# A change to a kernel

A Trainium2 kernel in Tile. Each change is traced through the code before it is run; then its result is given, and at the end why.

## The kernel

This version passes the check below. Parts that the changes do not touch are left out, as marked.

~~~python
from contextlib import ExitStack
import concourse.bass as bass
import concourse.tile as tile
from concourse import mybir
from concourse.bass import ds
from concourse.masks import make_identity
from concourse._compat import with_exitstack
F32 = mybir.dt.float32
I32 = mybir.dt.int32
AF = mybir.ActivationFunctionType
OP = mybir.AluOpType
AX = mybir.AxisListType
PSUM = bass.MemoryType.PSUM
DRAM = bass.MemoryType.DRAM
P = 128
EPS = 1e-5
OOB = 65536.0
def bcast_rows(ap, n):
    return bass.AP(tensor=ap.tensor, offset=ap.offset, ap=[[0, P], [1, n]])
@with_exitstack
def gnn_moe_kernel(ctx: ExitStack, tc: tile.TileContext, x, src, dst, wlT, b_l, wrT, gamma, beta,
                   wg1, bg1, wg2, bg2, w1, b1, g1T, be1T, w2, b2, g2T, be2T, w3, b3, out):
    nc = tc.nc
    N, D = x.shape
    NE = src.shape[0]
    E, _, H = w1.shape
    GH = wg1.shape[1]
    KD = D // P
    KH = H // P
    NT = -(-N // P)
    NP = NT * P
    BK = 32
    BL = -(-NE // (P * BK))
    NC = BK * BL
    TRASH = NP
    ROWS = TRASH + P
    W = D + 1
    KS = 18
    TG = P // KS
    NG = -(-NT // TG)
    LEN = NC + KS + 1
    assert D == 512 and H == 256 and N < OOB and ROWS < OOB and LEN * P < 1 << 24
    def rows(t):
        return min(P, N - t * P)
    const = ctx.enter_context(tc.tile_pool(name="const", bufs=1))
    dram = ctx.enter_context(tc.tile_pool(name="dram", bufs=1, space=DRAM))
    xn_d = dram.tile([NP, D], F32, name="xn_d")
    agg_d = dram.tile([ROWS, W], F32, name="agg_d")
    d_d = dram.tile([NP, D], F32, name="d_d")
    src_p = dram.tile([LEN, P], I32, name="src_p")
    dst_p = dram.tile([LEN, P], I32, name="dst_p")
    NQ = -(-NT // 7)
    ends = [-(-NT * q // NQ) for q in range(NQ + 1)]
    groups = [list(range(ends[q], ends[q + 1])) for q in range(NQ)]
    GMAX = max(len(g) for g in groups)
    SLOTS = (2 * N + E * (P - 1)) // P
    upto = [min(N, ends[q + 1] * P) for q in range(NQ)]
    done = [max(0, -(-(2 * n - E * (P - 1)) // P)) for n in upto[:-1]] + [SLOTS]
    RW = D + 16
    assert 1 + E <= RW - D
    xs_d = dram.tile([SLOTS + 1, P, RW], F32, name="xs_d")
    z_d = dram.tile([NT // 2, P, D], F32, name="z_d")
    identx = const.tile([P, P + 2], F32, name="identx")
    nc.vector.memset(identx[:, 0:1], 0.0)
    nc.vector.memset(identx[:, P + 1:], 0.0)
    ident = identx[:, 1:P + 1]
    make_identity(nc, ident)
    ones = const.tile([P, P], F32, name="ones")
    nc.vector.memset(ones, 1.0)
    mhalf = const.tile([P, KD], F32, name="mhalf")
    nc.vector.memset(mhalf, -0.5)
    mr = const.tile([P, NT, 2], F32, name="mr")
    nm = const.tile([P, NT], F32, name="nm")
    bn_a = const.tile([P, D], F32, name="bn_a")
    bn_b = const.tile([P, D], F32, name="bn_b")
    w1s = const.tile([P, KD, E, H], F32, name="w1s")
    w2s = const.tile([P, KH, E, H], F32, name="w2s")
    w3s = const.tile([P, KH, E, D], F32, name="w3s")
    b1s = const.tile([P, E, H], F32, name="b1s")
    b2s = const.tile([P, E, H], F32, name="b2s")
    b3s = const.tile([P, E, D], F32, name="b3s")
    gbe = const.tile([P, E, 4, KH], F32, name="gbe")
    wg1s = const.tile([P, KD, GH], F32, name="wg1s")
    bg1s = const.tile([GH, 1], F32, name="bg1s")
    wg2s = const.tile([GH + 1, E], F32, name="wg2s")
    order = const.tile([P, E], F32, name="order")
    expert = const.tile([P, E], F32, name="expert")
    slot = const.tile([P, SLOTS], F32, name="slot")
    tok = const.tile([P, NT], F32, name="tok")
    lower = const.tile([P, P], F32, name="lower")
    seg = const.tile([P, E, GMAX], F32, name="seg")
    seg2 = const.tile([P, 2, E], F32, name="seg2")
    isrow = const.tile([P, 2], F32, name="isrow")
    mr2 = const.tile([P, NT], F32, name="mr2")
    gts = [const.tile([GH + 1, P], F32, name=f"gts{i}") for i in range(2)]
    def route_numbers(pool):
        ints = []
        for f, pattern, base, mult in ((order, [[-1, E]], E, 0), (expert, [[1, E]], 0, 0),
                                       (slot, [[1, SLOTS]], 0, 0), (tok, [[P, NT]], 0, 1),
                                       (lower, [[1, P]], 0, -1)):
            i = pool.tile(list(f.shape), I32, name=f"ints{len(ints)}")
            nc.gpsimd.iota(i, pattern=pattern, base=base, channel_multiplier=mult)
            ints.append((f, i))
        def rest():
            for f, i in ints:
                nc.vector.tensor_copy(f, i)
            nc.vector.tensor_scalar(lower, lower, 0.0, None, op0=OP.is_gt)
            nc.vector.memset(seg, 1.0)
            nc.vector.memset(seg[:, :, 0:1], 0.0)
            nc.vector.memset(seg2, 1.0)
            nc.vector.memset(seg2[:, 1, 0:1], 0.0)
            nc.vector.tensor_scalar(isrow[:, 0:1], tok[:, NT - 1:NT], float(N), None, op0=OP.is_lt)
            nc.vector.tensor_scalar(isrow[:, 1:2], isrow[:, 0:1], -OOB, OOB, op0=OP.mult, op1=OP.add)
            nc.vector.tensor_scalar(mr2, mr[:, :, 1], 1.0, None, op0=OP.add)
            for g in gts:
                nc.vector.memset(g, 1.0)
        return rest
    with ExitStack() as gnn:
        big = gnn.enter_context(tc.tile_pool(name="big", bufs=1))
        edge = gnn.enter_context(tc.tile_pool(name="edge", bufs=1))
        first = ExitStack()
        prep = first.enter_context(tc.tile_pool(name="prep", bufs=1))
        work = first.enter_context(tc.tile_pool(name="rows", bufs=2))
        ps = gnn.enter_context(tc.tile_pool(name="ps", bufs=2, space=PSUM))
        fix = gnn.enter_context(tc.tile_pool(name="fix", bufs=1, space=PSUM))
        guard = tc.manual_schedule()
        guard.__enter__()
        wl = big.tile([P, KD, D], F32, name="wl")
        wr = big.tile([P, KD, D], F32, name="wr")
        gcol = big.tile([P, 3, KD], F32, name="gcol")
        shift = big.tile([P, D], F32, name="shift")
        sumd, sumq = bn_a, bn_b
        NU = -(-NT // 2)
        pairs = [list(range(2 * u, min(2 * u + 2, NT))) for u in range(NU)]
        X = {}
        def x_load(u):
            xt = work.tile([P, 2, D], F32, name="xt", bufs=6)
            n = sum(rows(t) for t in pairs[u])
            if n < P * len(pairs[u]):
                nc.vector.memset(xt[:, len(pairs[u]) - 1, :], 0.0)
            lo = pairs[u][0] * P
            if n >= P:
                k = n // P
                nc.sync.dma_start(xt[:, :k, :], x[lo:lo + k * P, :].rearrange("(j p) d -> p j d", p=P))
            if n % P:
                nc.sync.dma_start(xt[:n % P, n // P, :], x[lo + n // P * P:lo + n, :])
            X[u] = xt
        dst_i = prep.tile([P, NC], I32, name="dst_i")
        pad_i = prep.tile([P, 2, LEN - NC + P], I32, name="pad_i")
        full, tail = divmod(NE, NC)
        top = full // 32 * 32
        even = full // 16 * 16
        nc.vector.memset(dst_i[top:], int(OOB))
        nc.sync.dma_start(dst_i[:even], dst[:even * NC].rearrange("(p e) -> p e", e=NC))
        x_load(0)
        if even < full:
            nc.sync.dma_start(dst_i[even:full], dst[even * NC:full * NC].rearrange("(p e) -> p e", e=NC))
        if tail:
            nc.sync.dma_start(dst_i[full:full + 1, :tail], dst[full * NC:].rearrange("(o e) -> o e", o=1))
        nc.vector.memset(pad_i[:, 0, :], int(OOB))
        nc.vector.memset(pad_i[:, 1, :], 0)
        def copied(j, v, p):
            flat = p[:, :].rearrange("a b -> (a b)")
            n, m = divmod(NE, P)
            nc.sync.dma_start(flat[:n * P].rearrange("(a b) -> a b", b=n), v[:n * P].rearrange("(a b) -> a b", b=n))
            if m:
                nc.sync.dma_start(flat[n * P:NE].rearrange("(o e) -> o e", o=1), v[n * P:].rearrange("(o e) -> o e", o=1))
            n, m = divmod(LEN * P - NE, P)
            nc.sync.dma_start(flat[NE:NE + n * P].rearrange("(p e) -> p e", e=n), pad_i[:, j, :n])
            if m:
                nc.sync.dma_start(flat[NE + n * P:].rearrange("(o e) -> o e", o=1), pad_i[:1, j, :m])
        jrow_i = prep.tile([P, P], I32, name="jrow_i")
        jrow = edge.tile([P, P], F32, name="jrow")
        jrow_p = fix.tile([P, P], F32, name="jrow_p")
        nc.gpsimd.iota(jrow_i, pattern=[[1, P]], base=0, channel_multiplier=0)
        prow_i = prep.tile([P, 1], I32, name="prow_i")
        prow = edge.tile([P, 1], F32, name="prow")
        nc.gpsimd.iota(prow_i, pattern=[[0, 1]], base=0, channel_multiplier=1)
        tile_i = prep.tile([P, TG], I32, name="tile_i")
        nc.gpsimd.iota(tile_i, pattern=[[-KS, TG]], base=0, channel_multiplier=1)
        group_i = prep.tile([P, NG], I32, name="group_i")
        nc.gpsimd.iota(group_i, pattern=[[-TG, NG]], base=0, channel_multiplier=1)
        slot_i = prep.tile([P, TG, KS], I32, name="slot_i")
        nc.gpsimd.iota(slot_i, pattern=[[1, TG], [0, KS]], base=0, channel_multiplier=0)
        numbers = route_numbers(prep)
        NB = NG * TG + 1
        assert NB <= P
        nc.vector.tensor_copy(jrow, jrow_i)
        nc.vector.tensor_copy(jrow_p, jrow_i)
        nc.vector.tensor_copy(prow, prow_i)
        node = prep.tile([P, NB], F32, name="node")
        node_c = prep.tile([P, 1], F32, name="node_c")
        nc.vector.tensor_scalar(node, jrow[:, :NB], float(P), None, op0=OP.mult)
        nc.vector.tensor_scalar(node_c, prow, float(P), None, op0=OP.mult)
        def within(name, i, n, size):
            behind = prep.tile([P, n], F32, name=f"{name}_b")
            of = prep.tile([P, 2, n], F32, name=f"{name}_of")
            nc.vector.tensor_copy(behind, i)
            nc.vector.tensor_scalar(of[:, 0], behind, 0.0, None, op0=OP.is_ge)
            nc.vector.tensor_scalar(of[:, 1], behind, float(size), None, op0=OP.is_lt)
            nc.vector.tensor_mul(of[:, 0], of[:, 0], of[:, 1])
            nc.vector.tensor_mul(of[:, 1], of[:, 0], behind)
            left = prep.tile([P, 1], F32, name=f"{name}_l")
            nc.vector.tensor_reduce(left, of[:, 1], AX.X, OP.add)
            return of, left
        own, in_tile = within("own", tile_i, TG, KS)
        grp, in_group = within("grp", group_i, NG, TG)
        at_q = prep.tile([P, 2], F32, name="at_q")
        nc.vector.tensor_mul(own[:, 1], own[:, 0], jrow[:, :TG])
        nc.vector.tensor_reduce(at_q[:, 1:2], own[:, 1], AX.X, OP.add)
        nc.vector.tensor_copy(at_q[:, 0:1], in_tile)
        nc.vector.tensor_scalar(at_q, at_q, float(P), None, op0=OP.mult)
        off = prep.tile([P, NG], F32, name="off")
        nc.vector.tensor_scalar(off, jrow[:, :NG], float(TG * P), at_q[:, 1:2], op0=OP.mult, op1=OP.add)
        spread = prep.tile([P, P], F32, name="spread")
        nc.vector.memset(spread, 0.0)
        nc.vector.tensor_copy(spread[:, :TG * KS], slot_i.rearrange("p a b -> p (a b)"))
        nc.vector.tensor_scalar(spread[:, :TG * KS], spread[:, :TG * KS], in_group, None, op0=OP.is_equal)
        desc = prep.tile([P, 4], F32, name="desc")
        nc.vector.memset(desc, 0.0)
        samp = prep.tile([P, BK], F32, name="samp")
        cmp = prep.tile([P, NB, BK], F32, name="cmp")
        low = prep.tile([P, NB], F32, name="low")
        at_b = prep.tile([P, 1], F32, name="at_b")
        at_i = prep.tile([P, 1], I32, name="at_i")
        blk_i = prep.tile([P, BL], I32, name="blk_i")
        blk = prep.tile([P, BL], F32, name="blk")
        cnt = prep.tile([P, 1], F32, name="cnt")
        first_e = prep.tile([P, 1], F32, name="first_e")
        by_grp = prep.tile([P, NG], F32, name="by_grp")
        begin_i = prep.tile([P, NG], I32, name="begin_i")
        bad_i = edge.tile([P, 1], I32, name="bad_i")
        dcol = edge.tile([P, NG, P], F32, name="dcol")
        scol = edge.tile([P, NG, P], I32, name="scol")
        def sampled():
            nc.vector.tensor_copy(samp, dst_i.rearrange("p (b l) -> p b l", l=BL)[:, :, BL - 1])
            nc.vector.tensor_tensor(cmp, samp[:, None, :].to_broadcast([P, NB, BK]),
                                    node[:, :, None].to_broadcast([P, NB, BK]), op=OP.is_lt)
            nc.vector.tensor_reduce(low, cmp, AX.X, OP.add)
        def block_of():
            pb = ps.tile([P, 1], F32, name="pt")
            nc.tensor.matmul(pb[:NB], low, ones[:, 0:1], start=True, stop=True)
            nc.vector.tensor_scalar(at_b[:NB], pb[:NB], float(BL), None, op0=OP.mult)
            nc.vector.tensor_copy(at_i[:NB], at_b[:NB])
            nc.gpsimd.indirect_dma_start(
                out=blk_i[:NB], out_offset=None, in_=dst_p[:, :],
                in_offset=bass.IndirectOffsetOnAxis(ap=at_i[:NB, 0:1], axis=1))
        def first_of():
            nc.vector.tensor_copy(blk[:NB], blk_i[:NB])
            nc.vector.tensor_scalar(blk[:NB], blk[:NB], node_c[:NB], None, op0=OP.is_lt, op1=OP.add,
                                    accum_out=cnt[:NB])
            nc.vector.tensor_add(first_e[:NB], at_b[:NB], cnt[:NB])
            nc.vector.tensor_scalar(by_grp[:NB], grp[:NB, 0], first_e[:NB], None, op0=OP.mult)
            pb = ps.tile([P, NG], F32, name="pt")
            nc.tensor.matmul(pb, spread[:NB], by_grp[:NB], start=True, stop=True)
            nc.vector.tensor_scalar(by_grp, pb, at_q[:, 0:1], None, op0=OP.add)
            nc.vector.tensor_copy(begin_i, by_grp)
        SL = {}
        def slots_load(g):
            SL[g] = [prep.tile([P, P], I32, name=n, bufs=2) for n in ("sl_d", "sl_s")]
            for tl, p in zip(SL[g], (dst_p, src_p)):
                nc.gpsimd.indirect_dma_start(
                    out=tl, out_offset=None, in_=p[:, :],
                    in_offset=bass.IndirectOffsetOnAxis(ap=begin_i[:, g:g + 1], axis=1))
        def slots_turn(g):
            sl_d, sl_s = SL.pop(g)
            sf = prep.tile([P, 2, P], F32, name="sf", bufs=2)
            nc.vector.tensor_copy(sf[:, 0], sl_d)
            nc.vector.tensor_scalar(sf[:, 0], sf[:, 0], off[:, g:g + 1], None, op0=OP.subtract)
            nc.vector.tensor_copy(sf[:, 1], sl_s)
            pc = ps.tile([P, 2, P], F32, name="pt")
            for j in range(2):
                nc.tensor.transpose(pc[:, j], sf[:, j], ident)
            nc.vector.tensor_copy(dcol[:, g], pc[:, 0])
            nc.vector.tensor_copy(scol[:, g], pc[:, 1])
        def checked():
            less = cmp.rearrange("p a b -> p (a b)")
            nc.vector.scalar_tensor_tensor(less[:, :NC - 1], dst_i[:, :NC - 1], 0.0, dst_i[:, 1:],
                                           op0=OP.add, op1=OP.is_gt, accum_out=desc[:, 0:1])
            ends_ = prep.tile([P, 2], F32, name="ends_")
            nc.vector.tensor_copy(ends_[:, 0:1], dst_i[:, NC - 1:])
            nc.vector.tensor_copy(ends_[:, 1:2], dst_i[:, 0:1])
            pb = ps.tile([P, 2], F32, name="pt")
            nc.tensor.matmul(pb[:, 0:1], identx[:, 0:P], ends_[:, 0:1], start=True, stop=True)
            nc.tensor.matmul(pb[:NB - 1, 1:2], identx[:NB, 2:NB + 1], first_e[:NB], start=True, stop=True)
            nc.vector.tensor_tensor(desc[:, 1:2], pb[:, 0:1], ends_[:, 1:2], op=OP.is_gt)
            nc.vector.tensor_sub(cnt[:NB - 1], pb[:NB - 1, 1:2], first_e[:NB - 1])
            nc.vector.tensor_scalar(desc[:NB - 1, 2:3], cnt[:NB - 1], KS * P + 0.5, None, op0=OP.is_gt)
            nc.vector.tensor_reduce(desc[:, 3:4], desc[:, 0:3], AX.X, OP.add)
            pu = ps.tile([P, 1], F32, name="pt")
            nc.tensor.matmul(pu, ones, desc[:, 3:4], start=True, stop=True)
            nc.vector.tensor_scalar(bad_i, pu, 0.5, None, op0=OP.is_gt)
        NZ = NT // 2
        XT, Z = {}, {}
        def stats(u):
            for j, t in enumerate(pairs[u]):
                st = work.tile([P, 6], F32, name="st", bufs=4)
                nc.vector.bn_stats(st, X[u][:, j, :])
                nc.vector.bn_aggr(mr[:, t, :], st)
            v = mr[:, pairs[u][0]:pairs[u][-1] + 1, 1]
            nc.vector.tensor_scalar(v, v, EPS, None, op0=OP.add)
            nc.gpsimd.tensor_tensor(v, v, mhalf[:, :len(pairs[u])], op=OP.pow)
        def normed_rows(u):
            lo, hi = pairs[u][0], pairs[u][-1] + 1
            nc.vector.scalar_tensor_tensor(nm[:, lo:hi], mr[:, lo:hi, 0], -1.0, mr[:, lo:hi, 1],
                                           op0=OP.mult, op1=OP.mult)
            for j, t in enumerate(pairs[u]):
                nc.scalar.activation(X[u][:, j, :], X[u][:, j, :], AF.Identity, bias=nm[:, t:t + 1],
                                     scale=mr[:, t, 1:2])
        def rows_store(u):
            lo, n = pairs[u][0] * P, len(pairs[u])
            nc.sync.dma_start(xn_d[lo:lo + n * P, :].rearrange("(j p) d -> p j d", p=P), X[u][:, :n, :])
        def turned(work, rows_):
            pt = ps.tile([P, KD, P], F32, name="pt")
            for k in range(KD):
                nc.tensor.transpose(pt[:, k, :], rows_[:, k * P:(k + 1) * P], ident)
            xT = work.tile([P, KD, P], F32, name="xT")
            nc.scalar.copy(xT, pt)
            return xT
        def product(p, xT, w, start, stop, part=range(KD)):
            for k in part:
                nc.tensor.matmul(p, xT[:, k, :], w[:, k, :], start=start and k == 0, stop=stop and k == KD - 1)
        def shift_of(xT):
            pz = ps.tile([P, D], F32, name="ph")
            product(pz, xT, wr, True, False)
            product(pz, xT, wl, False, True)
            near = work.tile([P, D], F32, name="near", bufs=1)
            nc.scalar.copy(near, pz)
            pm = ps.tile([P, D], F32, name="pa")
            nc.tensor.matmul(pm, ones, near, start=True, stop=True)
            nc.scalar.mul(shift, pm, 1.0 / P)
        def z_of(u):
            xT = XT.pop(u)
            if u == 0:
                shift_of(xT)
            Z[u] = ps.tile([P, D], F32, name="ph")
            product(Z[u], xT, wr, True, True)
        def z_store(u):
            zt = work.tile([P, D], F32, name="zt")
            nc.vector.tensor_sub(zt, Z.pop(u), shift)
            nc.sync.dma_start(z_d[u], zt)
        nc.sync.dma_start(wr, wrT.rearrange("(k p) o -> p k o", p=P))
        x_load(1)
        copied(0, dst, dst_p)
        nc.sync.dma_start(wl, wlT.rearrange("(k p) o -> p k o", p=P))
        x_load(2)
        copied(1, src, src_p)
        x_load(3)
        steps = {3: sampled, 4: block_of, 6: first_of, NU: checked, NU + 1: numbers}
        steps.update({8 + g: (lambda g=g: slots_load(g)) for g in range(NG)})
        turns = {10 + g: g for g in range(NG)}
        for u in range(NU + 3):
            if u and u + 3 < NU:
                x_load(u + 3)
            if 0 <= u - 2 < NZ:
                z_of(u - 2)
            if 0 <= u - 1 < NU:
                normed_rows(u - 1)
            if u < NU:
                stats(u)
            if u in steps:
                steps[u]()
            if u in turns:
                slots_turn(turns[u])
            if 0 <= u - 1 < NZ:
                XT[u - 1] = turned(work, X[u - 1][:, 0, :])
            if 0 <= u - 3 < NZ:
                z_store(u - 3)
            if 0 <= u - 1 < NU:
                rows_store(u - 1)
            if u == 0:
                nc.vector.memset(sumd, 0.0)
                nc.vector.memset(sumq, 0.0)
        first.close()
        second = ExitStack()
        work = second.enter_context(tc.tile_pool(name="chunks", bufs=2))
        def mean_of(cnt):
            rc = work.tile([P, 2], F32, name="rc")
            nc.vector.tensor_scalar(rc[:, 0:1], cnt, 1.0, None, op0=OP.max)
            nc.vector.reciprocal(rc[:, 1:2], rc[:, 0:1])
            return rc[:, 1:2]
        def early(t):
            return t % 2 == 0 and t // 2 < NZ
        def own_load(work, t):
            a = work.tile([P, D], F32, name="xo", bufs=4)
            nc.sync.dma_start(a, z_d[t // 2] if early(t) else xn_d[t * P:(t + 1) * P, :])
            return a
        def summed(work, t, ph, z):
            r = rows(t)
            dt = work.tile([P, D], F32, name="dt", bufs=3)
            if early(t):
                nc.vector.tensor_add(dt, ph, z)
            else:
                nc.vector.tensor_sub(dt, ph, shift)
            sq = fix.tile([P, D], F32, name="sq")
            nc.scalar.activation(sq, dt, AF.Square)
            nc.vector.tensor_add(sumd[:r], sumd[:r], dt[:r])
            nc.vector.tensor_add(sumq[:r], sumq[:r], sq[:r])
            nc.sync.dma_start(d_d[t * P:(t + 1) * P, :], dt)
        later = [lambda i=i, v=v: nc.sync.dma_start(gcol[:, i, :], v.rearrange("(k p) -> p k", p=P))
                 for i, v in enumerate((gamma, beta, b_l))]
        later += [lambda: nc.sync.dma_start(wg1s, wg1.rearrange("(k p) g -> p k g", p=P)),
                  lambda: nc.sync.dma_start(bg1s, bg1.rearrange("(p o) -> p o", o=1)),
                  lambda: nc.sync.dma_start(wg2s[:GH], wg2),
                  lambda: nc.sync.dma_start(wg2s[GH:], bg2.rearrange("(o p) -> o p", o=1))]
        later += [lambda j=j, a=a: nc.sync.dma_start(gbe[:, :, j, :], a.rearrange("p (e k) -> p e k", k=KH))
                  for j, a in enumerate((g1T, be1T, g2T, be2T))]
        later += [lambda k=k: nc.sync.dma_start(w1s[:, k], w1[:, k * P:(k + 1) * P, :].rearrange("e p h -> p e h"))
                  for k in range(KD)]
        later += [lambda k=k: nc.sync.dma_start(w2s[:, k], w2[:, k * P:(k + 1) * P, :].rearrange("e p h -> p e h"))
                  for k in range(KH)]
        later += [lambda k=k: nc.sync.dma_start(w3s[:, k], w3[:, k * P:(k + 1) * P, :].rearrange("e p o -> p e o"))
                  for k in range(KH)]
        later += [lambda b=b, a=a: nc.sync.dma_start(b.rearrange("p e h -> p (e h)"),
                                                     bcast_rows(a, b.shape[1] * b.shape[2]))
                  for b, a in ((b1s, b1), (b2s, b2), (b3s, b3.rearrange("e o -> (e o)")))]
        n_later = len(later)
        SEL, OWN, PH, PA, RC = {}, {}, {}, {}, {}
        def selected(t):
            SEL[t] = work.tile([P, KS, P], F32, name="sel")
            nc.vector.tensor_tensor(SEL[t], jrow_p[:, None, :].to_broadcast([P, KS, P]),
                                    dcol[:, t // TG, (t % TG) * KS:(t % TG + 1) * KS, None].to_broadcast([P, KS, P]),
                                    op=OP.is_equal)
        def counted_edges(t):
            ss = work.tile([P, P], F32, name="ss")
            nc.vector.tensor_reduce(ss, SEL[t].rearrange("p k j -> p j k"), AX.X, OP.add)
            return ss
        def mean_turned(t):
            ag = work.tile([P, D], F32, name="ag", bufs=1)
            nc.scalar.activation(ag, PA.pop(t), AF.Copy, scale=RC.pop(t))
            PA[t] = turned(work, ag)
        def mean_product(t, k):
            if early(t) and k == 0:
                PH[t] = ps.tile([P, D], F32, name="ph")
            product(PH[t], PA[t], wl, early(t), True, [k])
        def own_product(t, k):
            if k == 0:
                PH[t] = ps.tile([P, D], F32, name="ph")
            product(PH[t], OWN[t], wr, True, False, [k])
        def between(t, k):
            if t and k == 2:
                mean_turned(t - 1)
            if k == 3:
                pc = ps.tile([P, 1], F32, name="pt")
                nc.tensor.matmul(pc, ss, ones[:, 0:1], start=True, stop=True)
                RC[t] = mean_of(pc)
                if t + 1 < NT:
                    selected(t + 1)
            if t and k in (5, 7, 9, 11):
                mean_product(t - 1, (k - 5) // 2)
            if t and k == 12:
                summed(work, t - 1, PH.pop(t - 1), OWN.pop(t - 1))
                PA.pop(t - 1)
            if t + 1 < NT and not early(t + 1):
                if k == 12:
                    OWN[t + 1] = turned(work, OWN[t + 1])
                if 14 <= k < 14 + KD:
                    own_product(t + 1, k - 14)
            if k == 13 and t + 3 < NT:
                OWN[t + 3] = own_load(work, t + 3)
            if k == 13:
                while later and len(later) * (NT - 4) > (NT - 5 - t) * n_later:
                    with nc.allow_non_contiguous_dma(reason="a feature to a partition"):
                        later.pop(0)()
        assert KS == 18 and KD == 4
        selected(0)
        for t in range(min(3, NT)):
            OWN[t] = own_load(work, t)
        for t in range(NT):
            ss = counted_edges(t)
            PA[t] = ps.tile([P, D], F32, name="pa")
            for k in range(KS):
                xg = work.tile([P, D], F32, name="xg", bufs=10)
                c = (t % TG) * KS + k
                nc.gpsimd.indirect_dma_start(
                    out=xg, out_offset=None, in_=xn_d[:, :],
                    in_offset=bass.IndirectOffsetOnAxis(ap=scol[:, t // TG, c:c + 1], axis=0))
                nc.tensor.matmul(PA[t], SEL[t][:, k, :], xg, start=(k == 0), stop=(k == KS - 1))
                between(t, k)
            SEL.pop(t)
        mean_turned(NT - 1)
        for k in range(KD):
            mean_product(NT - 1, k)
        summed(work, NT - 1, PH.pop(NT - 1), OWN.pop(NT - 1))
        guard.__exit__(None, None, None)
        second.close()
        second = ExitStack()
        work = second.enter_context(tc.tile_pool(name="other", bufs=2))
        flag = nc.values_load(bad_i[0:1, 0:1], skip_runtime_bounds_check_because="it is 0 or 1")
        with tc.If(flag > 0):
            zero = work.tile([P, D], F32, name="zero", bufs=1)
# ... lines 492 to 495 left out
            before = work.tile([P, P], F32, name="before", bufs=1)
            trash = work.tile([P, 1], F32, name="trash", bufs=1)
            trash_i = work.tile([P, 1], I32, name="trash_i", bufs=1)
# ... lines 499 to 501 left out
            with tc.For_i(0, NC, 1) as i:
                dc = work.tile([P, 1], F32, name="fdc", bufs=1)
                di = work.tile([P, 1], I32, name="fdi", bufs=1)
                sc = work.tile([P, 1], I32, name="fsc", bufs=1)
                with nc.allow_non_contiguous_dma(reason="an edge to a partition"):
                    nc.sync.dma_start(di, dst_p[ds(i, 1), :].rearrange("o p -> p o"))
                    nc.sync.dma_start(sc, src_p[ds(i, 1), :].rearrange("o p -> p o"))
                nc.vector.tensor_copy(dc, di)
                xg = work.tile([P, D], F32, name="xg")
# ... lines 511 to 513 left out
                pd = ps.tile([P, P], F32, name="pt")
                nc.tensor.transpose(pd, dc.to_broadcast([P, P]), ident)
                res = work.tile([P, W], F32, name="res", bufs=1)
                pa = ps.tile([P, D], F32, name="pa")
                m = work.tile([P, P], F32, name="m", bufs=1)
                nc.vector.tensor_scalar(m, pd, dc, None, op0=OP.is_equal, op1=OP.add, accum_out=res[:, D:])
                earlier = work.tile([P, 2], F32, name="earlier", bufs=1)
                mb = work.tile([P, P], F32, name="mb", bufs=1)
                nc.vector.scalar_tensor_tensor(mb, m, 1.0, before, op0=OP.mult, op1=OP.mult,
                                               accum_out=earlier[:, 0:1])
                nc.tensor.matmul(pa, m, xg, start=True, stop=True)
                nc.scalar.copy(res[:, :D], pa)
                fx = work.tile([P, 3], F32, name="fx", bufs=1)
                fi = work.tile([P, 1], I32, name="fi", bufs=1)
# ... lines 528 to 538 left out
            for t in range(NT):
                at = work.tile([P, W], F32, name="at")
# ... lines 541 to 543 left out
                ph = ps.tile([P, D], F32, name="ph")
                if not early(t):
                    product(ph, turned(work, z), wr, True, False)
                product(ph, turned(work, at[:, :D]), wl, early(t), True)
                summed(work, t, ph, z)
        second.close()
        work = gnn.enter_context(tc.tile_pool(name="nodes", bufs=1))
        sums = ps.tile([P, 2, KD], F32, name="pt")
        for i, s in enumerate((sumd, sumq)):
            for k in range(KD):
                nc.tensor.matmul(sums[:, i, k:k + 1], s[:, k * P:(k + 1) * P], ones[:, 0:1],
                                 start=True, stop=True)
        mom = work.tile([P, 4, KD], F32, name="mom")
        mean, var, ta, tb = (mom[:, i] for i in range(4))
# ... lines 558 to 567 left out
        for v, bn in ((ta, bn_a), (tb, bn_b)):
            pr = ps.tile([P, KD, P], F32, name="pa")
# ... lines 570 to 572 left out
    wts = ctx.enter_context(tc.tile_pool(name="wts", bufs=1))
    sb = ctx.enter_context(tc.tile_pool(name="sb", bufs=2))
    ps = ctx.enter_context(tc.tile_pool(name="ps2", bufs=1, space=PSUM))
    t2s = []
    for i in range(2):
        t2s.append(wts.tile([P, GMAX, RW], F32, name=f"t2{i}"))
    state = wts.tile([P, 2, E], F32, name="state0")
    total = wts.tile([P, 2], F32, name="total0")
    nc.vector.memset(state, 0.0)
    nc.vector.memset(total, 0.0)
    listed = wts.tile([P, 2, SLOTS], F32, name="listed")
    nc.vector.memset(listed[:, 0], float(SLOTS))
    nc.vector.memset(listed[:, 1], 0.0)
    def no_tokens(a):
        nc.vector.memset(a, 0.0)
        nc.vector.memset(a[:, D:D + 1], OOB)
        return a
    JOBS = {}
    class Step:
        def __init__(self):
            self.mv = sb.tile([P, 3, 3], F32, name="mv", bufs=6)
            self.used = []
        def stats(self, row, a):
            st = sb.tile([P, 6], F32, name=f"st{row}", bufs=3)
            nc.vector.bn_stats(st, a)
            nc.vector.bn_aggr(self.mv[:, row, 0:2], st)
            self.used.append(row)
            return self.mv[:, row, 1:2], self.mv[:, row, 2:3]
        def scales(self):
            if self.used:
                lo, hi = min(self.used), max(self.used) + 1
                assert hi - lo == len(self.used)
                self.part = self.mv[:, lo:hi]
                nc.vector.tensor_scalar(self.part[:, :, 1], self.part[:, :, 1], EPS, None, op0=OP.add)
                nc.gpsimd.tensor_tensor(self.part[:, :, 1], self.part[:, :, 1], mhalf[:, :hi - lo], op=OP.pow)
        def shifts(self):
            if self.used:
                nc.vector.scalar_tensor_tensor(self.part[:, :, 2], self.part[:, :, 0], -1.0,
                                               self.part[:, :, 1], op0=OP.mult, op1=OP.mult)
                self.used = []
    def normed(out_, in_, scale_shift):
        nc.scalar.activation(out_, in_, AF.Identity, bias=scale_shift[1], scale=scale_shift[0])
    tokens, PL = {}, {}
    def token_load(q, j):
        t = groups[q][j]
        r = rows(t)
        xt = sb.tile([P, D], F32, name="xt", bufs=5)
        dt = sb.tile([P, D], F32, name="dt", bufs=3)
        if r < P:
            nc.vector.memset(xt, 0.0)
        nc.sync.dma_start(xt[:r], x[t * P:t * P + r, :])
        nc.sync.dma_start(dt, d_d[t * P:(t + 1) * P, :])
        tokens[q, j] = xt, dt
    def token_scale(q, j):
        dt = tokens[q, j][1]
        nc.vector.tensor_mul(dt, dt, bn_a)
        nc.vector.tensor_add(dt, dt, bn_b)
    def token_shift(q, j):
        t = groups[q][j]
        xt = tokens[q, j][0]
        nc.scalar.activation(xt, xt, AF.Identity, bias=nm[:, t:t + 1], scale=mr2[:, t:t + 1])
    def token_sum(q, j, step):
        t = groups[q][j]
        r = rows(t)
        xt, dt = tokens[q, j]
        nc.vector.scalar_tensor_tensor(xt, dt, 0.0, xt, op0=OP.max, op1=OP.add)
        w = nc.sync.dma_start(out[t * P:t * P + r, :], xt[:r])
        tc.declare_no_dep(w.ins, group="added", reason="rows that no expert has seen yet")
        tokens[q, j] = xt, step.stats(0, xt)
    def token_norm(q, j):
        xt, ss = tokens[q, j]
        normed(t2s[q % 2][:, j, :D], xt, ss)
    def token_turn(q, j):
        pt = ps.tile([P, KD, P], F32, name="pt", bufs=3)
        for k in range(KD):
            nc.tensor.transpose(pt[:, k, :], t2s[q % 2][:, j, k * P:(k + 1) * P], ident)
        tt = sb.tile([P, KD, P], F32, name="tt")
        nc.scalar.copy(tt, pt)
        tokens[q, j] = tt
    def token_gate(q, j):
        tt = tokens.pop((q, j))
        pg = ps.tile([GH, P], F32, name="pg")
        for k in range(KD):
            nc.tensor.matmul(pg, wg1s[:, k, :], tt[:, k, :], start=(k == 0), stop=(k == KD - 1))
        g = gts[j % 2]
        nc.scalar.activation(g[:GH], pg, AF.Gelu, bias=bg1s)
        tokens[q, j] = g
    def token_logits(q, j):
        g = tokens.pop((q, j))
        if j == 0:
            PL[q] = ps.tile([P, GMAX, E], F32, name="pl")
        nc.tensor.matmul(PL[q][:, j, :], g, wg2s, start=True, stop=True)
    def row_scatter(at, rows_):
        st = nc.gpsimd.indirect_dma_start(
            out=xs_d.rearrange("n p c -> (n p) c"), out_offset=bass.IndirectOffsetOnAxis(ap=at, axis=0),
            in_=rows_, in_offset=None, bounds_check=SLOTS * P - 1, oob_is_err=False)
        tc.declare_no_dep(st.ins, group="rows", reason="every row is written once")
        tc.declare_no_dep(st.ins, group="full", reason="a full tile gets no more rows")
        tc.add_to_no_dep_group("rows", st.ins)
    ROUTE = {}
    def route(q):
# ... lines 674 to 679 left out
        def small(name):
            return sb.tile([P, GMAX, E], F32, name=name, bufs=1)[:, :n]
        a, o, m, ahead = small("ga"), small("go"), small("gm"), small("gp")
        mm = sb.tile([P, 2, GMAX, E], F32, name="gmm", bufs=1)[:, :, :n]
        am = sb.tile([P, 2, GMAX, E], F32, name="gam", bufs=1)[:, :, :n]
        s = sb.tile([P, 4, GMAX], F32, name="gs", bufs=1)[:, :, :n]
        cw = t2[:, :n, D + 1:D + 1 + E]
        def wide(v):
            return v[:, :, None].to_broadcast([P, n, E])
        def each(v, k=n):
            return v[:, None, :].to_broadcast([P, k, E])
# ... lines 691 to 708 left out
        pr = ps.tile([P, 2, GMAX, E], F32, name="pl")
        nc.tensor.matmul(pr[:, 0, :n], lower, m, start=True, stop=True)
        nc.tensor.matmul(pr[:, 1, :n], ones, m, start=True, stop=True)
        yield
        nc.vector.tensor_add(s[:, 0], s[:, 2], s[:, 3])
# ... lines 714 to 718 left out
        tot = sb.tile([P, E, GMAX], F32, name="tot", bufs=1)
        inc = sb.tile([P, E, GMAX], F32, name="inc", bufs=1)
# ... lines 721 to 727 left out
        f = sb.tile([P, 10, E], F32, name="rf", bufs=1)
        f_i = sb.tile([P, 2, E], I32, name="rf_i", bufs=1)
# ... lines 730 to 738 left out
        new_state = wts.tile([P, 2, E], F32, name=f"state{(q + 1) % 2}")
        new_total = wts.tile([P, 2], F32, name=f"total{(q + 1) % 2}")
        nc.vector.scalar_tensor_tensor(new_state[:, 0], tiles[:, 1], -float(P), rowsum, op0=OP.mult, op1=OP.add)
        kinds = sb.tile([P, 2, E], F32, name="kinds", bufs=1)
        incl = sb.tile([P, 2, E], F32, name="incl", bufs=1)
        excl = sb.tile([P, 2, E], F32, name="excl", bufs=1)
# ... lines 745 to 763 left out
        nc.vector.scalar_tensor_tensor(o, a, float(P), o, op0=OP.mult, op1=OP.add)
        pos = sb.tile([P, 2, GMAX], I32, name="pos")
        pf = sb.tile([P, 2, GMAX], F32, name="pf", bufs=1)
# ... lines 767 to 776 left out
        KM = max((min(SLOTS, 2 * upto[i] // P) if i < NQ - 1 else SLOTS) - (done[i - 1] if i else 0) for i in range(NQ))
        h1 = sb.tile([P, KM, E], F32, name="h1", bufs=1)[:, :k]
        h2 = sb.tile([P, KM, E], F32, name="h2", bufs=1)[:, :k]
        v = sb.tile([P, 3, KM], F32, name="hv", bufs=1)[:, :, :k]
# ... lines 781 to 802 left out
        jobs = wts.tile([P, 2, m], I32, name=f"jobs{q}")
# ... lines 804 to 811 left out
        if last:
            free = sb.tile([P, 3, E], F32, name="free", bufs=1)
            free_i = wts.tile([P, E], I32, name="free_i")
# ... lines 815 to 823 left out
    def send(q, j):
        for i in range(2):
            row_scatter(ROUTE[q][:, i, j:j + 1], t2s[q % 2][:, j, :])
    XE, EV, XT, HN, HT, OE = {}, {}, {}, {}, {}, {}
    PE_, DVE_, ACT_, SP_ = (mybir.EngineType.PE, mybir.EngineType.DVE, mybir.EngineType.Activation,
                            mybir.EngineType.SP)
    def job_load(p):
        sl, e = JOBS[p]
        at = nc.values_load(sl, engines=[SP_], min_val=0, max_val=SLOTS,
                            skip_runtime_bounds_check_because="a tile's number, or SLOTS")
        xe = sb.tile([P, RW], F32, name="xe", bufs=4)
        ld = nc.sync.dma_start(xe, xs_d[ds(at, 1)].rearrange("o p c -> p (o c)"))
        tc.add_to_no_dep_group("full", ld.ins)
        XE[p] = xe
    def job_turn(p):
        xe = XE.pop(p)
        e = nc.values_load(JOBS[p][1], engines=[PE_, DVE_, ACT_], min_val=0, max_val=E - 1,
                           skip_runtime_bounds_check_because="an expert's number")
        to = sb.tile([P, 1], I32, name="to", bufs=14)
        cw = sb.tile([P, 1], F32, name="cw", bufs=14)
# ... lines 844 to 846 left out
        pt = ps.tile([P, KD, P], F32, name="pt", bufs=3)
        for k in range(KD):
            nc.tensor.transpose(pt[:, k, :], xe[:, k * P:(k + 1) * P], ident)
        XT[p] = sb.tile([P, KD, P], F32, name="xT")
        nc.scalar.copy(XT[p], pt)
    def layer(p, i, step):
        e = EV[p][0]
        lhs, w, b, kk = (XT, w1s, b1s, KD) if i == 0 else (HT, w2s, b2s, KH)
        lhs = lhs.pop(p)
        pm = ps.tile([P, H], F32, name="pm", bufs=2)
        for k in range(kk):
            nc.tensor.matmul(pm, lhs[:, k, :], w[:, k, ds(e, 1), :].rearrange("p o h -> p (o h)"),
                             start=(k == 0), stop=(k == kk - 1))
        hn = sb.tile([P, H], F32, name=f"hn{i}", bufs=3)
        nc.vector.tensor_add(hn, pm, b[:, ds(e, 1), :].rearrange("p o h -> p (o h)"))
        HN[p] = hn, step.stats(1 + i, hn)
    def layer_norm(p):
        hn, ss = HN[p]
        normed(hn, hn, ss)
    def layer_turn(p, i):
        e = EV[p][0]
        hn, _ = HN.pop(p)
        hT = sb.tile([P, KH, P], F32, name=f"hT{i}")
        pt = ps.tile([P, KD, P], F32, name="pt", bufs=3)
        for k in range(KH):
            nc.tensor.transpose(pt[:, k, :], hn[:, k * P:(k + 1) * P], ident)
        for k in range(KH):
            gb = gbe[:, ds(e, 1), :, k].rearrange("p o j -> p (o j)")
            nc.scalar.activation(hT[:, k, :], pt[:, k, :], AF.Gelu,
                                 bias=gb[:, 2 * i + 1:2 * i + 2], scale=gb[:, 2 * i:2 * i + 1])
        HT[p] = hT
    def job_product(p):
        e = EV[p][0]
        hT = HT.pop(p)
        po = ps.tile([P, D], F32, name="po")
        for k in range(KH):
            nc.tensor.matmul(po, hT[:, k, :], w3s[:, k, ds(e, 1), :].rearrange("p o h -> p (o h)"),
                             start=(k == 0), stop=(k == KH - 1))
        OE[p] = po
    def job_bias(p):
        e = EV[p][0]
        oe = sb.tile([P, D], F32, name="oe", bufs=3)
        nc.vector.tensor_add(oe, OE[p], b3s[:, ds(e, 1), :].rearrange("p o h -> p (o h)"))
        OE[p] = oe
    def job_weigh(p):
        nc.scalar.mul(OE[p], OE[p], EV[p][2])
    def job_out(p):
        _, to, _ = EV.pop(p)
        st = nc.gpsimd.indirect_dma_start(
            out=out[:, :], out_offset=bass.IndirectOffsetOnAxis(ap=to[:, 0:1], axis=0),
            in_=OE.pop(p), in_offset=None, bounds_check=N - 1, oob_is_err=False, compute_op=OP.add)
        tc.add_to_no_dep_group("added", st.ins)
    flat = [(q, j) for q in range(NQ) for j in range(len(groups[q]))]
    seq, LAGS = [], 8
    let_in = 0
    tprev = Step()
    def at(lag):
        return seq[-1 - lag] if lag < len(seq) else None
    def enter():
        n = sum(a is not None for a in seq)
        seq.append(flat[n] if n < let_in else None)
    def move():
        nonlocal tprev
# ... lines 910 to 930 left out
    def loads(n):
        nonlocal loaded
        while loaded < min(n, SLOTS) and next(q for q in range(NQ) if loaded < done[q]) in sent:
            job_load(loaded)
            loaded += 1
    def run(s, prev, moves=False, do=(), late=()):
        def on(lag):
            return 0 <= s - lag < SLOTS
# ... lines 939 to 985 left out
    W = {}
    def begin(q):
        W[q] = route(q)
    def part(q):
        return next(W[q], "end") != "end"
    def listed_all(q):
        while part(q):
            pass
        sent.add(q)
    MATH = 7
    def let(q):
        nonlocal let_in
        let_in = sum(len(g) for g in groups[:q + 1])
    with tc.manual_schedule():
# ... lines 1000 to 1008 left out
        for i in range(n0):
# ... lines 1010 to 1012 left out
            if i == 3:
                listed_all(0)
                no = sb.tile([P, RW], F32, name="xe", bufs=4)
# ... lines 1016 to 1032 left out
                def put(where, i, f, *args):
                    where[min(i, n - 1)].append(lambda: f(*args))
# ... lines 1035 to 1057 left out
def kernel(**inputs):
# ... lines 1059 to 1062 left out
    E, H = a["L0_ffn_g1"].shape
    def columns(v):
        return v.reshape(E * H // P, P).T
    g, f = "L0_gnn_", "L0_ffn_"
    args = {
        "x": a["x"], "src": a["src"], "dst": a["dst"],
        "wlT": a[g + "W_l"].T, "b_l": a[g + "b_l"], "wrT": a[g + "W_r"].T,
        "gamma": a[g + "gamma"], "beta": a[g + "beta"],
# ... lines 1071 to 1076 left out
    }
    nc = bacc.Bacc("TRN2", target_bir_lowering=False, num_devices=1)
    arrays, aps = {}, []
    for name, v in args.items():
        v = np.ascontiguousarray(v)
        arrays[f"in_{name}"] = v
        aps.append(nc.dram_tensor(f"in_{name}", v.shape, mybir.dt.from_np(v.dtype), kind="ExternalInput").ap())
    aps.append(nc.dram_tensor("out_0", a["x"].shape, F32, kind="ExternalOutput").ap())
# ... lines 1085 to 1089 left out
~~~

## The check

Each version is built for the chip and then run in the instruction-level simulator with its race detector on. The run must end, and the outputs must be finite and agree with the reference within bounds. A version can fail by a data race, a semaphore race, a deadlock, NaN or inf, wrong values, a read of memory that it has not written, or a refusal by the build. The simulator fills memory that was never written with NaN and refuses most reads of bytes that still belong to an earlier tile. Tile gives a tile its slot at its first write; tiles of one tag take their slots in the order in which the code first writes them, while other ready work may be reordered; a deadlock over slots is found when the kernel is built.

## Change 1, to the kernel above

~~~diff
--- before.py
+++ after.py
@@ -162,13 +162,13 @@
         def copied(j, v, p):
             flat = p[:, :].rearrange("a b -> (a b)")
             n, m = divmod(NE, P)
-            nc.sync.dma_start(flat[:n * P].rearrange("(a b) -> a b", b=n), v[:n * P].rearrange("(a b) -> a b", b=n))
+            nc.scalar.dma_start(flat[:n * P].rearrange("(a b) -> a b", b=n), v[:n * P].rearrange("(a b) -> a b", b=n))
             if m:
-                nc.sync.dma_start(flat[n * P:NE].rearrange("(o e) -> o e", o=1), v[n * P:].rearrange("(o e) -> o e", o=1))
+                nc.scalar.dma_start(flat[n * P:NE].rearrange("(o e) -> o e", o=1), v[n * P:].rearrange("(o e) -> o e", o=1))
             n, m = divmod(LEN * P - NE, P)
-            nc.sync.dma_start(flat[NE:NE + n * P].rearrange("(p e) -> p e", e=n), pad_i[:, j, :n])
+            nc.scalar.dma_start(flat[NE:NE + n * P].rearrange("(p e) -> p e", e=n), pad_i[:, j, :n])
             if m:
-                nc.sync.dma_start(flat[NE + n * P:].rearrange("(o e) -> o e", o=1), pad_i[:1, j, :m])
+                nc.scalar.dma_start(flat[NE + n * P:].rearrange("(o e) -> o e", o=1), pad_i[:1, j, :m])
         jrow_i = prep.tile([P, P], I32, name="jrow_i")
         jrow = edge.tile([P, P], F32, name="jrow")
         jrow_p = fix.tile([P, P], F32, name="jrow_p")
@@ -310,50 +310,50 @@
         def rows_store(u):
             lo, n = pairs[u][0] * P, len(pairs[u])
             nc.sync.dma_start(xn_d[lo:lo + n * P, :].rearrange("(j p) d -> p j d", p=P), X[u][:, :n, :])
-        def turned(work, rows_):
+        def turned(work, rows_, bufs=2):
             pt = ps.tile([P, KD, P], F32, name="pt")
             for k in range(KD):
                 nc.tensor.transpose(pt[:, k, :], rows_[:, k * P:(k + 1) * P], ident)
-            xT = work.tile([P, KD, P], F32, name="xT")
+            xT = work.tile([P, KD, P], F32, name="xT", bufs=bufs)
             nc.scalar.copy(xT, pt)
             return xT
         def product(p, xT, w, start, stop, part=range(KD)):
             for k in part:
                 nc.tensor.matmul(p, xT[:, k, :], w[:, k, :], start=start and k == 0, stop=stop and k == KD - 1)
-        def shift_of(xT):
+        near = prep.tile([P, D], F32, name="near")
+        def shift_near():
             pz = ps.tile([P, D], F32, name="ph")
-            product(pz, xT, wr, True, False)
-            product(pz, xT, wl, False, True)
-            near = work.tile([P, D], F32, name="near", bufs=1)
+            product(pz, XT[0], wr, True, False)
+            product(pz, XT[0], wl, False, True)
             nc.scalar.copy(near, pz)
+        def shift_of():
             pm = ps.tile([P, D], F32, name="pa")
             nc.tensor.matmul(pm, ones, near, start=True, stop=True)
             nc.scalar.mul(shift, pm, 1.0 / P)
         def z_of(u):
-            xT = XT.pop(u)
-            if u == 0:
-                shift_of(xT)
             Z[u] = ps.tile([P, D], F32, name="ph")
-            product(Z[u], xT, wr, True, True)
+            product(Z[u], XT.pop(u), wr, True, True)
         def z_store(u):
-            zt = work.tile([P, D], F32, name="zt")
+            zt = w3s[:, 0, u % 4, :]
             nc.vector.tensor_sub(zt, Z.pop(u), shift)
             nc.sync.dma_start(z_d[u], zt)
+        copied(0, dst, dst_p)
         nc.sync.dma_start(wr, wrT.rearrange("(k p) o -> p k o", p=P))
         x_load(1)
-        copied(0, dst, dst_p)
+        x_load(2)
         nc.sync.dma_start(wl, wlT.rearrange("(k p) o -> p k o", p=P))
-        x_load(2)
+        x_load(3)
         copied(1, src, src_p)
-        x_load(3)
-        steps = {3: sampled, 4: block_of, 6: first_of, NU: checked, NU + 1: numbers}
+        steps = {3: sampled, 4: block_of, 6: first_of, NU - 4: checked, NU - 3: numbers}
         steps.update({8 + g: (lambda g=g: slots_load(g)) for g in range(NG)})
         turns = {10 + g: g for g in range(NG)}
-        for u in range(NU + 3):
+        for u in range(NU + 4):
             if u and u + 3 < NU:
                 x_load(u + 3)
-            if 0 <= u - 2 < NZ:
-                z_of(u - 2)
+            if u == 3:
+                shift_of()
+            if 0 <= u - 3 < NZ:
+                z_of(u - 3)
             if 0 <= u - 1 < NU:
                 normed_rows(u - 1)
             if u < NU:
@@ -363,9 +363,11 @@
             if u in turns:
                 slots_turn(turns[u])
             if 0 <= u - 1 < NZ:
-                XT[u - 1] = turned(work, X[u - 1][:, 0, :])
-            if 0 <= u - 3 < NZ:
-                z_store(u - 3)
+                XT[u - 1] = turned(work, X[u - 1][:, 0, :], 4)
+            if u == 2:
+                shift_near()
+            if 0 <= u - 4 < NZ:
+                z_store(u - 4)
             if 0 <= u - 1 < NU:
                 rows_store(u - 1)
             if u == 0:
~~~

### Trace

1. The hunks, in order.
 - `copied`: four `nc.sync.dma_start` become `nc.scalar.dma_start`. They touch `dst_p`, `src_p` and `pad_i`.
 - `turned`: gains `bufs=2`, passed to tag `xT`.
 - `near`: moves from pool `work` to `prep`. `shift_of` splits into `shift_near` (`ph`, reads `XT[0]`) and `shift_of` (`pa`, writes `shift`).
 - `z_of`: no longer calls `shift_of`.
 - `z_store`: tile `zt` is replaced by the slice `w3s[:, 0, u % 4, :]`.
 - Load order: `copied(0)` first, then `wr`, `x_load(1)`, `x_load(2)`, `wl`, `x_load(3)`, `copied(1)`.
 - `steps`: `checked` goes from key `NU` to `NU - 4`, `numbers` from `NU + 1` to `NU - 3`.
 - Loop: `range(NU + 4)`; `z_of` at `u - 3`, `z_store` at `u - 4`, `shift_near` at u = 2, `shift_of` at u = 3, `turned(..., 4)`.

2. The `copied` queue. Is a DMA from ScalarE legal, and is its data in place? The Trainium skill's DMA page lists ACT beside SP as an HWDGE issuer for plain copies. These are plain copies with no cast. Both `pad_i` halves are written by `nc.vector.memset(pad_i[:, 0, :], int(OOB))` and its twin before either call. The gather in `block_of` reads `dst_p` through a tile, so Tile orders it after the copies with semaphores; queue order is not relied on. This place closes.

3. `xT` slots. The loop passes 4 for every `xT` of the `rows` pool. `XT[0]` is written at u = 1, `XT[1]` at u = 2, and `XT[2]` at u = 3 after `z_of(0)` has popped `XT[0]`. `shift_near` reads `XT[0]` at u = 2 without popping it. Two are live between trips and four slots exist. Calls with the default 2 come from later pools that already have `bufs=2`. No wait cycle arises.

4. PSUM. Tag `ph` has two slots. `pz` is written at u = 2 and freed by `nc.scalar.copy(near, pz)`. `Z[0]` is written at u = 3. At u = 4 `z_of(1)` takes the other slot, then `z_store(0)` frees the first. At u = 5 `z_of(2)` takes that one. The last trip, u = NU + 3, stores index NU - 1 if it is below NZ, so every Z is drained. `pm` uses `pa` once. The banks are three tags times two, plus `jrow_p` and `sq`: eight, unchanged.

5. `near` and `shift`. `near` is filled whole from `pz` at u = 2, read by the matmul in `shift_of` at u = 3, and `shift` is first read by `z_store(0)` at u = 4. `prep` stays open until `first.close()`. The writes precede the reads.

6. `w3s` as staging. Does the later weight load collide with it? Each `zt` is written whole by `tensor_sub` before `nc.sync.dma_start(z_d[u], zt)` reads it. `z_store(0)` and `z_store(4)` share expert slice 0, so the second write is a write after a DMA read of the same tile, which Tile tracks. The `later` list then writes all of `w3s[:, k]` after the loop, before any expert product reads it. The index needs E of at least 4; the value of E is not printed, so that point stays open but has no sign of trouble. Space: `zt` gave back 2 x 2048 bytes, `xT` takes 2 x 2048 more, and `near` moves its 2048. The sum is unchanged.

7. `xt` slots. At trip u, `x_load(u + 3)` makes tiles u - 1 to u + 3 live, five out of six. `rows_store(u - 1)` still ends the oldest. The reordered loads keep the first-write order 0, 1, 2, 3. Closed.

8. The moved `checked`. At key NU - 4 it reads `dst_i`, `cmp`, `first_e` and `identx`. `first_e` is written at u = 6. Could the `update` with keys 8 + g overwrite NU - 4 or NU - 3? NG is ceil(NT / 7) and NU is ceil(NT / 2). With NT = 40, NU = 20 and NG = 6, so the gathers hold keys 8 to 13 while the moved ones are 16 and 17. N is not given; for NT well above 31 the keys are disjoint. At a large NT, `checked` keeps its inputs.

9. The moved `numbers`. It is `rest()` from `route_numbers(prep)`. Its int tiles are filled by iota before the loop, and `prep` is open. It writes `seg`, `seg2`, `isrow` and `gts`, which need nothing from the loop. One line does: `nc.vector.tensor_scalar(mr2, mr[:, :, 1], 1.0, None, op0=OP.add)` reads column 1 of all NT rows of `mr`.

10. Who writes `mr` by then? Only `stats(u)` does, through `nc.vector.bn_aggr(mr[:, t, :], st)` and the eps and pow lines, for the tiles in `pairs[u]`. No memset covers `mr`. In a trip `if u < NU: stats(u)` stands before `if u in steps: steps[u]()`. With NU = 20, `numbers` runs at u = 17 after `stats(0)` to `stats(17)`, which cover tiles 0 to 35. Tiles 36 to 39, of u = 18 and u = 19, have not been written. Under the old key NU + 1 = 21 all were written, which is how the earlier version closed this.

11. Could the schedule save it? The late `bn_aggr` writes come after the read in the code, so the dependency is write after read, and Tile keeps the read first. Nothing computes `mr2` again in the printed lines. `mr` is a `const` tile, allocated once and held for the whole kernel, with no earlier tile at its place, so the read meets bytes that were never written, which the simulator fills with NaN.

12. Reach of the damage. `mr2` is the `scale=mr2[:, t:t + 1]` of `token_shift`, so the last three or four node tiles would carry NaN into `xt`, then `out` and the gating. The first event is still the read in `rest()` during the last trips of the first loop, long before any output.

13. If the key collision of step 8 reached `NU - 3` at a small NT, `numbers` would be dropped and its tiles read unwritten.

14. Weighing. Queue change, slot counts, staging in `w3s` and the split of `shift_of` all close. The certain fault, on every schedule, is `mr2` computed from `mr[:, :, 1]` two trips before the last statistics exist. The forecast is failure by reading never-written memory; the same fault could be reported as NaN if the simulator names only the value, which is the second candidate. The build is not expected to object, since every operand is legal.

Verdict before the run: it reads memory that it has not written, or goes out of bounds (chance of passing: 3 in 100).

### Result

The version read memory that it had not written, or went out of bounds.

~~~text
RuntimeError: Attempt to read data for sbuf tensor mr_78 (id: 9) accessed memory that's partially uninitialized
~~~

## Trying a fix

Steps 9 to 11 found it: `mr_78` (id 9) is tile `mr`, and "partially uninitialized" is its column 1, read for `mr2` at key `NU - 3`, before the last two `stats` calls. Only that read needs moving; `checked` and the rest of `numbers` can stay early.

~~~diff
--- before.py
+++ after.py
@@ -112,5 +112,4 @@
             nc.vector.tensor_scalar(isrow[:, 0:1], tok[:, NT - 1:NT], float(N), None, op0=OP.is_lt)
             nc.vector.tensor_scalar(isrow[:, 1:2], isrow[:, 0:1], -OOB, OOB, op0=OP.mult, op1=OP.add)
-            nc.vector.tensor_scalar(mr2, mr[:, :, 1], 1.0, None, op0=OP.add)
             for g in gts:
                 nc.vector.memset(g, 1.0)
@@ -374,4 +373,5 @@
                 nc.vector.memset(sumd, 0.0)
                 nc.vector.memset(sumq, 0.0)
+        nc.vector.tensor_scalar(mr2, mr[:, :, 1], 1.0, None, op0=OP.add)
         first.close()
         second = ExitStack()
~~~

After the loop every `stats(u)` has been issued, so all `NT` rows of `mr` are written, and Tile orders the read after the Pool `pow`. Both `mr` and `mr2` are `const` tiles, so no space or slot changes, and `token_shift` reads `mr2` much later. Remaining risks are a hidden one in the `w3s` staging, which needs `E` of at least 4, and `checked` being displaced by a gather key at small `NT`. Chance of passing: 88 in 100.

The patched version passed the check.

The run confirms that with the `mr2` line after the loop every read passes; the patched version was not run on a chip. The patch cures the fault. It gives up the early place of that single line, while the rest of `numbers` stays at `NU - 3`. The forecast's two risks did not appear. `steps.update` can still displace `checked` at another size, such as NT = 31, where `NU - 4` is 12, a gather key.

## Why change 1 failed

The rule: a read must follow, in the code, the writes that supply every part of what it reads. Tile orders the later writes after the earlier read, so no semaphore brings the statistics forward. Before the change, the key `NU + 1` stood two trips after `stats(NU - 1)`, and that position alone protected the `mr2` line.

A chip would be harmed (not run): `mr2` is not recomputed in the printed lines and is the `scale` in `token_shift`, so the last tiles' rows would be scaled by one plus whatever the leftover SBUF bytes hold.

The trace in hindsight. Steps 9 to 11 decided it: the `mr2` line, its only printed writers, and the order kept by a write-after-read dependency. One detail of step 8 is false: `checked` does not read `cmp`, it only writes it, as the output `less`; the verdict does not rest on that.

The message settles step 13's doubt for `numbers`: its read took place, so the gather keys did not drop it. The patched version keeps the `w3s[:, 0, u % 4, :]` staging, the `xT` slots, the scalar-queue copies and `NU - 4: checked`; together they pass the simulator's check, which bears out E of at least 4. Step 8's NT = 40 was an example, not a printed size.

To carry over. When a deferred step is moved to an earlier trip of a loop, list everything it reads and check that the writes supplying each part, and the final value of that part, come before the new position in the code.
